# A change to a kernel

A Trainium2 kernel in raw Bass. Each change is traced through the code before it is run; then its result is given, and at the end why.

## The inputs

From the reference program:

~~~python
kernel_name = 'mk_macaron_d1_jaxref_r8_658e68'
_drawn_inputs = setup_inputs
def setup_inputs(seed: int=0):
    np.random.seed(seed)
    _w = jnp.asarray
    def _L0_attn_setup():
        import jax, jax.numpy as jnp
        import numpy as np
        D_MODEL = 128
        N_HEADS = 16
        HEAD_DIM = D_MODEL // N_HEADS
        SCALE = HEAD_DIM ** (-0.5)
        def apply_rotary(x):
            seq_len = x.shape[-2]
            freqs = 10000.0 ** (jnp.arange(0, HEAD_DIM, 2.0, dtype=jnp.float32) / HEAD_DIM)
            t = jnp.arange(seq_len, dtype=jnp.float32)
            angles = t[:, None] * freqs[None, :]
            sin = jnp.sin(angles)[None, None]
            cos = jnp.cos(angles)[None, None]
            x1, x2 = (x[..., ::2], x[..., 1::2])
            return jnp.concatenate([x1 * cos - x2 * sin, x2 * cos + x1 * sin], axis=-1)
        key = jax.random.key(seed)
        ks = jax.random.split(key, 5)
        B, T = (2, 256)
        std = D_MODEL ** (-0.5)
        return {'x': jax.random.normal(ks[0], (B, T, D_MODEL), dtype=jnp.float32), 'qkv_w': jax.random.normal(ks[1], (D_MODEL, 3 * D_MODEL), dtype=jnp.float32) * std, 'qkv_b': jnp.zeros((3 * D_MODEL,), dtype=jnp.float32), 'out_w': jax.random.normal(ks[2], (D_MODEL, D_MODEL), dtype=jnp.float32) * std, 'out_b': jnp.zeros((D_MODEL,), dtype=jnp.float32)}
    _L0_attn_in = _L0_attn_setup()
    def _L0_ffn_setup():
        import jax, jax.numpy as jnp
        import numpy as np
        B, T, C = (4, 256, 128)
        E, F, K = (8, 256, 2)
        key = jax.random.key(seed)
        k0, k1, k2, k3 = jax.random.split(key, 4)
        s = lambda d: 1.0 / np.sqrt(d)
        x = jax.random.normal(k0, (B, T, C), dtype=jnp.float32)
        Wr = jax.random.normal(k1, (E, C), dtype=jnp.float32) * s(C)
        W1 = jax.random.normal(k2, (E, 2 * F, C), dtype=jnp.float32) * s(C)
        W2 = jax.random.normal(k3, (E, C, F), dtype=jnp.float32) * s(F)
        return {'x': x, 'Wr': Wr, 'W1': W1, 'W2': W2}
    _L0_ffn_in = _L0_ffn_setup()
    _d = {'L0_attn_x': _L0_attn_in['x'], 'L0_attn_qkv_w': _L0_attn_in['qkv_w'], 'L0_attn_qkv_b': _L0_attn_in['qkv_b'], 'L0_attn_out_w': _L0_attn_in['out_w'], 'L0_attn_out_b': _L0_attn_in['out_b'], 'L0_ffn_Wr': _L0_ffn_in['Wr'], 'L0_ffn_W1': _L0_ffn_in['W1'], 'L0_ffn_W2': _L0_ffn_in['W2']}
    _x0 = _d['L0_attn_x']
    _d['L0_attn_x'] = jax.random.normal(jax.random.fold_in(jax.random.key(seed), 1), (4, 1024, 128), dtype=_x0.dtype)
    del _x0
    return _d
def setup_inputs(seed=0):
    import zlib
    import numpy as np
    out = dict(_drawn_inputs(seed))
    spreads = {'L0_attn_qkv_b': (0.0, 0.1), 'L0_attn_out_b': (0.0, 0.1)}
    factors = {}
    for name, (base, spread) in spreads.items():
        noise = np.random.default_rng([zlib.crc32(name.encode()), seed]).standard_normal(out[name].shape)
        drawn = base * np.exp(spread * noise) if base else spread * noise
        out[name] = jnp.asarray(drawn.astype(out[name].dtype))
    for name, factor in factors.items():
        out[name] = (out[name] * factor).astype(out[name].dtype)
    return out
~~~

## The kernel

This version passes the check below. Parts that the changes do not touch are left out, as marked.

~~~python
from contextlib import ExitStack
import numpy as np
import concourse.bass as bass
from concourse import mybir
F32 = mybir.dt.float32
BF16 = mybir.dt.bfloat16
F16 = mybir.dt.float16
U32 = mybir.dt.uint32
I32 = mybir.dt.int32
ALU = mybir.AluOpType
ACT = mybir.ActivationFunctionType
AX_X = mybir.AxisListType.X
P = 128
B, T, D = 4, 1024, 128
H, HD = 16, 8
E, F = 8, 256
N = B * T
EPS = 1e-5
BLK = 2 * F // P
X_SCALE = 2.0 ** 11
W_EXP = 14
TINY = 2.0 ** -99
SCALE = float(HD) ** -0.5
CH = 512
TPC = CH // P
NCH = N // CH
CPB = T // CH
NH = B * H
KB = T // P
PARTS = 3
K_PARTS = (0, 0, 0, 1, 1, 2)
Q_PARTS = (0, 1, 2, 0, 1, 0)
GROUPS = len(K_PARTS)
STACK = GROUPS * HD
STORED = 16 * GROUPS * 2
ROWS = STACK + PARTS
HALF = 64
QUARTERS = 4
QW = T // QUARTERS
VW = 32
PIECE = H * CH // P
QSLOTS = 4
LAG = 2
PSLOTS = 8
HALVES = 2 * KB
MT_AT = 10
OUT_AT = 6
COPY_AT = 3
SCORE_BANKS = (0, 1, 2)
OUT_BANK = 7
MAX_BANK = 3
FIRST_PAIRS = 3
FIRST_MT_AT = 4
W_GROUPS = ((0, 1), (1, 2), (2, 4), (4, 6), (6, 8))
W_DONE = [sum(4 + b - a for a, b in W_GROUPS if a <= e) for e in range(E)]
NEWTON = 3
def at_least(eng, sem, count):
    if isinstance(count, int) and count <= 0:
        return
    eng.wait_ge(sem, count)
# ... lines 61 to 86 left out
    def back(last, n):
        return last and (last[0], last[1] - n, last[2])
BANKS = Banks()
class Order:
    def __init__(self, eng, sem):
        self.eng, self.sem, self.base, self.k = eng, sem, 0, 0
    def start(self, base):
        self.base, self.k = base, 0
    def mark(self, ins):
        self.k += 1
        ins.then_inc(self.sem, 1)
    def wait(self):
        self.eng.wait_ge(self.sem, self.base + self.k)
    def then(self, ins):
        self.mark(ins)
        self.wait()
def steps(eng, count, per, body):
    rounds = count // per
    for u in range(per):
        body(0, u)
    with eng.Fori(1, rounds - 1) as r:
        for u in range(per):
            body(r, u)
    for u in range(per):
        body(rounds - 1, u)
def build(nc, x_in, qkv_w, qkv_b, v_b, out_w, out_b, wr_t, w1_in, w2_t, cos_t, sin_t, out):
    q_stack = nc.dram_tensor("q_stack", (NH, STACK, T), BF16).ap()
    k_stack = nc.dram_tensor("k_stack", (NH, STACK, T), BF16).ap()
    rdens = nc.dram_tensor("rdens", (NCH, 2, H, QW), F32).ap()
    o_parts = nc.dram_tensor("o_parts", (NH, P, QW), F32).ap()
    with ExitStack() as ctx:
        def sb(name, shape, dt=F32):
            return ctx.enter_context(nc.sbuf_tensor(name, shape, dt))
        def sem(name):
            return ctx.enter_context(nc.semaphore(name))
# ... lines 122 to 131 left out
        bqk = sb("bqk", [P, 2])
# ... lines 133 to 135 left out
        cos = sb("cos", [P, T])
        sin = sb("sin", [P, T])
# ... lines 138 to 140 left out
        X = sb("X", [P, N // P, D])
        V = sb("V", [P, B, H, KB, HD])
# ... lines 143 to 152 left out
        x2n = sb("x2n", [P, TPC, D])
        x2T = sb("x2T", [P, CH])
        logits = sb("logits", [P, TPC, E])
        top = sb("top", [P, TPC, 8])
        top_id = sb("top_id", [P, TPC, 8], U32)
        top_idf = sb("top_idf", [P, 2, TPC])
        gap = sb("gap", [P, TPC])
        tanh_gap = sb("tanh_gap", [P, TPC])
        wt = sb("wt", [P, 2, TPC])
        pick = sb("pick", [P, 2, TPC, E])
        rw = sb("rw", [P, 2, TPC, E])
        sg = sb("sg", [P, 2, CH])
        act = sb("act", [P, 2, 2, CH])
        rot = sb("rot", [P, 2, 2, CH])
        qf = sb("qf", [P, 2, CH])
        rest = sb("rest", [P, 2, CH])
        parts = sb("parts", [P, 2, PARTS, CH], BF16)
        Q_all = sb("Q", [P, QSLOTS // 2, T], BF16)
        K_all = sb("K", [P, QSLOTS // 2, T], BF16)
        Q = [Q_all[u // 2 * HALF:(u // 2 + 1) * HALF, u % 2, :] for u in range(QSLOTS)]
        K = [K_all[u // 2 * HALF:(u // 2 + 1) * HALF, u % 2, :] for u in range(QSLOTS)]
        probs = sb("probs", [P, PSLOTS, T])
        w1_rows = [probs[:, e // 2, e % 2 * 2 * F:(e % 2 + 1) * 2 * F].rearrange("p (k d) -> p k d", k=BLK)
                   for e in range(E)]
        vh = sb("vh", [P, 2, KB, VW])
        mx = sb("mx", [P, 2, KB])
        negm = sb("negm", [P, 2, KB])
        mparts = sb("mparts", [P, 2, PARTS, KB], BF16)
        mrow = sb("mrow", [PARTS * KB, 2, P], BF16)
        ot = sb("ot", [P, 2, QW])
        att = sb("att", [P, 2, CH])
        den = sb("den", [P, PIECE])
        rden_thin = sb("rden_thin", [P, PIECE])
        rden = sb("rden", [P, 2, CH])
        attn = sb("attn", [P, CH])
        ps = ctx.enter_context(nc.psum_tensor("ps", [P, 8, 512], F32))
        hid = [ps[:, 0, :], ps[:, 1, :], ps[:, 2, :], ps[:, 3, :]]
        ypsum = [ps[:, 4 + s, :].rearrange("p (t c) -> p t c", t=TPC) for s in range(2)]
        tpsum = ps[:, 6, :]
        qk_bank = [ps[:, 7, :], tpsum]
# ... lines 193 to 230 left out
        silu_done = sem("silu_done")
        act_ready = sem("act_ready")
        y_in_psum = sem("y_in_psum")
        acc_done = sem("acc_done")
        x2n_ready = sem("x2n_ready")
        x2T_in_psum = sem("x2T_in_psum")
        x2T_ready = sem("x2T_ready")
        qk_in_psum = sem("qk_in_psum")
        v_in_psum = sem("v_in_psum")
        v_ready = sem("v_ready")
        rot_ready = sem("rot_ready")
        rot_sum = sem("rot_sum")
        hi_ready = sem("hi_ready")
        rest_ready = sem("rest_ready")
        mid_ready = sem("mid_ready")
        lo_ready = sem("lo_ready")
        stored = [sem("q_stored"), sem("k_stored")]
        head_loaded = [sem(f"head_loaded{u}") for u in range(QSLOTS)]
        max_in_psum = sem("max_in_psum")
        max_read = sem("max_read")
        mparts_ready = sem("mparts_ready")
        mT_in_psum = sem("mT_in_psum")
        mrow_ready = sem("mrow_ready")
        mrow_loaded = [sem(f"mrow_loaded{u}") for u in range(QSLOTS)]
        vh_ready = sem("vh_ready")
# ... lines 256 to 270 left out
        def alone(eng):
            eng.sem_inc(waits_passed, 1)
        block = ctx.enter_context(nc.Block())
        @block.sync
        def _(sp):
            def load_x(c0, c1, done):
                sp.dma_start(X[:, TPC * c0:TPC * c1, :],
                             x_in[CH * c0:CH * c1, :].rearrange("(t p) d -> p t d", p=P)).then_inc(done, 16)
            def load_rows(e):
                sp.dma_start(w1_rows[e], w1_in[e].rearrange("(k p) c -> p k c", p=P)).then_inc(rows_loaded[e], 16)
            def load_w2(e):
                sp.dma_start(w2[:, e, :, :], w2_t[:, e, :, :]).then_inc(w2_loaded[e], 16)
            load_x(0, 1, x_loaded[0])
            load_rows(0)
            sp.dma_start(wr[:], wr_t).then_inc(router_loaded, 16)
            load_rows(1)
            load_x(1, 2, x_loaded[1])
            load_rows(2)
            for e in range(E):
                load_w2(e)
                if e + 3 < E:
                    load_rows(e + 3)
            load_x(2, NCH, x_loaded[2])
            for where, weight in ((wqkv[:], qkv_w), (bqk[:], qkv_b), (bv[:], v_b.to_broadcast((P, D))), (wo[:], out_w),
                                  (bo[:], out_b.to_broadcast((P, D))), (cos[:], cos_t), (sin[:], sin_t)):
                sp.dma_start(where, weight).then_inc(w_loaded, 16)
            def store_parts(r, u, only=(0, 1)):
                for w, stack, which in ((0, q_stack, Q_PARTS), (1, k_stack, K_PARTS)):
                    if w not in only:
                        continue
                    sp.wait_ge(lo_ready, 4 * r + 2 * u + w + 1)
                    for g, i in enumerate(which):
                        for a in range(2):
                            row = g * HD + a * HD // 2
                            dst = stack[bass.ds(r * H, H), row:row + HD // 2, u * CH:(u + 1) * CH]
                            sp.dma_start(dst, parts[a * HALF:(a + 1) * HALF, w, i, :]).then_inc(stored[w], 16)
            def load_head(r, u):
                n = QSLOTS * r + u
                at_least(sp, probs_used, KB * (n - QSLOTS + 1))
                for tile, stack in ((Q, q_stack), (K, k_stack)):
                    sp.dma_start(tile[u][0:STACK, :],
                                 stack[bass.ds(n, 1)].rearrange("n s t -> (n s) t")).then_inc(head_loaded[u], 16)
            for u in range(CPB):
                store_parts(0, u)
            with sp.Fori(1, NCH // CPB - 1) as r:
                for u in range(CPB):
                    store_parts(r, u)
            for w in range(2):
                sp.wait_ge(stored[w], STORED * (NCH - 2))
            sp.wait_ge(stacks_ready, 1)
            for u in range(3):
                load_head(0, u)
            store_parts(NCH // CPB - 1, 0)
            def load_mrow(r, u):
                n = QSLOTS * r + u
                sp.wait_ge(mrow_ready, n + 1)
                sp.dma_start(Q[u][STACK:ROWS, :].rearrange("p (t c) -> p t c", t=KB),
                             mrow[:, u % 2, :]).then_inc(mrow_loaded[u], 16)
            def store_o(r, u):
                n = QSLOTS * r + u
                sp.wait_ge(ot_ready, n + 1)
                sp.dma_start(o_parts[bass.ds(n, 1)].rearrange("n p q -> (n p) q"), ot[:, u % 2, :]).then_inc(ot_stored[u % 2], 16)
            def later(r, u, by):
                return r + (u + by) // QSLOTS, (u + by) % QSLOTS
            store_parts(NCH // CPB - 1, 1, only=(0,))
            load_mrow(0, 0)
            store_parts(NCH // CPB - 1, 1, only=(1,))
            for w in range(2):
                sp.wait_ge(stored[w], STORED * NCH)
            def head(r, u, load=True, rows=True):
                if load:
                    load_head(*later(r, u, 3))
                if not (isinstance(r, int) and r == 0 and u == 0):
                    store_o(*later(r, u, -1))
                if rows:
                    load_mrow(*later(r, u, 1))
            def load_den(r, u):
                c = CPB * r + u
                at_least(sp, den_inverted, c)
                for a in range(2):
                    src = o_parts[bass.ds(r * H, H), VW * (2 * u + a) + HD, :].rearrange("h (s q) -> h s q", q=PIECE)
                    sp.dma_start(den[a * HALF:(a + 1) * HALF, :], src).then_inc(den_loaded, 16)
            def load_att(r, u):
                c = CPB * r + u
                sp.wait_ge(den_inverted, c + 1)
                sp.dma_start(rdens[bass.ds(c, 1)].rearrange("c a h (s q) -> (c a h s) q", q=PIECE),
                             rden_thin[:]).then_inc(rden_stored, 16)
                at_least(sp, attn_ready, c - 1)
                alone(sp)
                sp.wait_ge(rden_stored, 16 * (c + 1))
                for a in range(2):
                    at = P // QUARTERS * (2 * u + a)
                    sp.dma_start(att[:, u, a * QW:(a + 1) * QW], o_parts[bass.ds(r * H, H), at:at + HD, :]).then_inc(att_loaded[u], 16)
                    thin = rdens[bass.ds(c, 1), a].rearrange("c h q -> (c h) q").unsqueeze(1).to_broadcast((H, HD, QW))
                    sp.dma_start(rden[:, u, a * QW:(a + 1) * QW], thin).then_inc(att_loaded[u], 16)
            for u in range(QSLOTS):
                head(0, u)
            with sp.Fori(1, NH // QSLOTS - 1) as r:
                for u in range(QSLOTS):
                    head(r, u)
            last = NH // QSLOTS - 1
            for s in range(2):
                sp.wait_ge(ot_stored[s], 16 * ((NH - QSLOTS - s) // 2))
            load_den(0, 0)
            for u in range(QSLOTS):
                head(last, u, load=u < 1, rows=u < 3)
                if u == 0:
                    load_att(0, 0)
                    load_den(0, 1)
            store_o(last, QSLOTS - 1)
            for s in range(2):
                sp.wait_ge(ot_stored[s], 16 * NH // 2)
            def store_out(c):
                sp.wait_ge(acc_done, E * (NCH + c + 1))
                row = c * CH
                sp.dma_start(out[bass.ds(row, CH), :].rearrange("(t p) d -> p t d", p=P),
                             X[:, bass.ds(c * TPC, TPC), :]).then_inc(out_stored, 16)
            load_att(0, 1)
            load_den(1, 0)
            def tail(r, u, att_ahead=True, den_ahead=True):
                if att_ahead:
                    load_att(r + 1, u)
                if den_ahead:
                    load_den(r + 1 + u, 1 - u)
                store_out(CPB * r + u)
# ... lines 396 to 404 left out
        def _(pool):
# ... lines 406 to 409 left out
            for e in range(E):
                seq.then(nc.gpsimd.memset(expert_id[:, e:e + 1], float(e)))
            nc.gpsimd.tensor_copy(identb[:], ident[:]).then_inc(consts_ready, 1)
            def qk_sum(c, w):
                z = 2 * c + w
                pool.wait_ge(rot_ready, z + 1)
                at_least(pool, mid_ready, z - 1)
                nc.gpsimd.tensor_tensor(qf[:, w, :], rot[:, w, 0, :], rot[:, w, 1, :], ALU.add).then_inc(rot_sum, 1)
            def qk_rest(c, w):
                z = 2 * c + w
                pool.wait_ge(rot_sum, z + 1)
                pool.wait_ge(hi_ready, z + 1)
                nc.gpsimd.tensor_tensor(rest[:, w, :], qf[:, w, :], parts[:, w, 0, :], ALU.subtract).then_inc(rest_ready, 1)
            def qk_lo(c, w):
                z = 2 * c + w
                pool.wait_ge(rest_ready, z + 1)
                pool.wait_ge(mid_ready, z + 1)
                nc.gpsimd.tensor_tensor(parts[:, w, 2, :], rest[:, w, :], parts[:, w, 1, :], ALU.subtract).then_inc(lo_ready, 1)
            def split(c):
                for w in range(2):
                    qk_sum(c, w)
                    qk_rest(c, w)
                    qk_lo(c, w)
# ... lines 433 to 435 left out
            seq.then(nc.gpsimd.memset(K_all[32:HALF, :, :], 1.0))
            nc.gpsimd.memset(K_all[HALF + 32:P, :, :], 1.0).then_inc(stacks_ready, 1)
            pool.wait_ge(stacks_ready, 1)
            with pool.Fori(1, NCH // CPB - 1) as r:
                for u in range(CPB):
                    split(CPB * r + u)
            split(NCH - 2)
            PER = 4
            order0 = seq.base + seq.k
            def max_parts(r, u):
                n = QSLOTS * r + u
                s = u % 2
                seq.start(PER * n + order0)
                pool.wait_ge(max_read, KB * (n + 1))
                at_least(pool, mT_in_psum, n - 1)
                alone(pool)
                seq.then(nc.gpsimd.tensor_scalar(negm[:, 0, :], mx[:, s, :], -1.0, None, ALU.mult))
                alone(pool)
                seq.then(nc.gpsimd.tensor_copy(mparts[:, s, 0, :], negm[:, 0, :]))
                seq.then(nc.gpsimd.tensor_tensor(negm[:, 1, :], negm[:, 0, :], mparts[:, s, 0, :], ALU.subtract))
                alone(pool)
                seq.then(nc.gpsimd.tensor_copy(mparts[:, s, 1, :], negm[:, 1, :]))
                nc.gpsimd.tensor_tensor(mparts[:, s, 2, :], negm[:, 1, :], mparts[:, s, 1, :], ALU.subtract).then_inc(mparts_ready, 1)
            def v_head(r, u):
                n = QSLOTS * r + u
                at_least(pool, probs_used, KB * (n - 1))
                alone(pool)
                nc.gpsimd.tensor_copy(vh[:, u % 2, :, 0:HD],
                                      V[:].rearrange("p b h k d -> p (b h) k d")[:, bass.ds(n, 1), :, :]
                                      .rearrange("p n k d -> p (n k) d")).then_inc(vh_ready, 1)
            pool.wait_ge(stacks_ready, 1)
            last_chunk = NCH - 1
            qk_sum(last_chunk, 0)
            qk_rest(last_chunk, 0)
            qk_lo(last_chunk, 0)
            qk_sum(last_chunk, 1)
            max_parts(0, 0)
            qk_rest(last_chunk, 1)
            qk_lo(last_chunk, 1)
            pool.wait_ge(v_ready, NCH)
            def head(r, u):
                if not (isinstance(r, int) and r == 0 and u == 0):
                    max_parts(r, u)
                v_head(r, u)
            for u in range(QSLOTS):
                head(0, u)
            with pool.Fori(1, NH // QSLOTS - 1) as r:
                for u in range(QSLOTS):
                    head(r, u)
            for u in range(QSLOTS):
                head(NH // QSLOTS - 1, u)
        @block.scalar
        def _(sc):
            def xT_copy(p, k, bank=tpsum):
                sc.wait_ge(xT_in_psum, p + 1)
                at_least(sc, logits_in_psum, p - 1)
                nc.scalar.activation(xnT[:, k, :], bank, ACT.Copy).then_inc(xnT_ready, 1)
                at_least(sc, value_in_psum, 2 * E * (p - 1))
                nc.scalar.activation(x_hi[:, k, :], bank, ACT.Copy, scale=X_SCALE).then_inc(x_hi_ready, 1)
            def scale_rows(e):
                sc.wait_ge(w_order, W_DONE[e])
                sc.wait_ge(rows_loaded[e], 16)
                at_least(sc, wT_in_psum, e - 1)
                for k in range(BLK):
                    last = nc.scalar.activation(w1_scaled[:, e % 2, k, :], w1_rows[e][:, k, :], ACT.Copy,
                                                scale=w_scale[:, e, k:k + 1])
                last.then_inc(w_scaled, 1)
            def w_hi_part(e):
                sc.wait_ge(wT_in_psum, e + 1)
                nc.scalar.activation(w1_hi[:, e, :], wpsum[min(e, 1)], ACT.Copy).then_inc(w_hi_ready, 1)
            def x2T_copy(c):
                sc.wait_ge(x2T_in_psum, c + 1)
                at_least(sc, v_in_psum, c)
                nc.scalar.activation(x2T[:], tpsum, ACT.Copy).then_inc(x2T_ready, 1)
            def hi_part(c, w):
                sc.wait_ge(rot_sum, 2 * c + w + 1)
                at_least(sc, stored[w], STORED * c)
                nc.scalar.activation(parts[:, w, 0, :], qf[:, w, :], ACT.Copy).then_inc(hi_ready, 1)
            def mid_part(c, w):
                sc.wait_ge(rest_ready, 2 * c + w + 1)
                nc.scalar.activation(parts[:, w, 1, :], rest[:, w, :], ACT.Copy).then_inc(mid_ready, 1)
            def tanh_of_gap(p):
                sc.wait_ge(gap_ready, p + 1)
                nc.scalar.activation(tanh_gap[:], gap[:], ACT.Tanh, scale=0.5).then_inc(tanh_ready, 1)
            def ffn_chunk(p, k, more, back, weights):
                for e in range(E):
                    for j in range(2):
                        a = 2 * (E * p + e) + j
                        sc.wait_ge(gate_in_psum, a + 1)
                        at_least(sc, act_ready, a - 1)
                        nc.scalar.activation(sg[:, j, :], hid[2 * j], ACT.Silu,
# ... lines 527 to 545 left out
            def ffn(p0, with_qkv):
                def chunk(c, u, more=True, back=True, weights=False):
                    ffn_chunk(p0 + c, u, more, c - 1 if back and with_qkv else None, weights)
                chunk(0, 0, back=False, weights=with_qkv)
                chunk(1, 1)
                with sc.Fori(1, NCH // CPB - 1) as r:
                    for u in range(CPB):
                        chunk(CPB * r + u, u)
                chunk(NCH - 2, 0)
                chunk(NCH - 1, 1, more=False)
            scale_rows(0)
            w_hi_part(0)
            xT_copy(0, 0)
            scale_rows(1)
            tanh_of_gap(0)
            ffn(0, True)
            x2T_copy(NCH - 1)
            hi_part(NCH - 1, 0)
            mid_part(NCH - 1, 0)
            hi_part(NCH - 1, 1)
            def mrow_copy(r, u, beside):
                n = QSLOTS * r + u
                sc.wait_ge(mT_in_psum, n + 1)
                if not (isinstance(r, int) and r == 0 and u < 2):
                    back = (u - 2) % QSLOTS
                    sc.wait_ge(mrow_loaded[back], 16 * (r + (1 if u >= 2 else 0)))
                nc.scalar.activation(mrow[:, u % 2, :], mpsum[beside], ACT.Copy).then_inc(mrow_ready, 1)
            def o_copy(r, u):
                n = QSLOTS * r + u
                sc.wait_ge(probs_used, KB * (n + 1))
                if not (isinstance(r, int) and r == 0 and u < 2):
                    sc.wait_ge(ot_stored[u % 2], 16 * (2 * r + u // 2))
                nc.scalar.activation(ot[:, u % 2, :], opsum[u], ACT.Copy).then_inc(ot_ready, 1)
            def head(r, u, more=True, first=False):
                n = QSLOTS * r + u
                for i in range(HALVES):
                    kb, j = i // 2, i % 2
                    if i == MT_AT and more:
                        mrow_copy(r + (u + 1) // QSLOTS, (u + 1) % QSLOTS, u)
                    sc.wait_ge(scores_in_psum, HALVES * n + i + 1)
                    if j == 0:
                        at_least(sc, probs_used, KB * (n - 1) + kb + 1)
                    nc.scalar.activation(probs[:, kb % PSLOTS, j * CH:(j + 1) * CH], score[u][i],
                                         ACT.Exp, scale=SCALE).then_inc(probs_ready, 1)
                    if i == COPY_AT and not first:
                        o_copy(r + (u - 1) // QSLOTS, (u - 1) % QSLOTS)
                    if i == 5 and not more:
                        xT_copy(NCH, 0, early_t)
            mrow_copy(0, 0, 0)
            mid_part(NCH - 1, 1)
            for u in range(QSLOTS):
                head(0, u, first=(u == 0))
            with sc.Fori(1, NH // QSLOTS - 1) as r:
                for u in range(QSLOTS):
                    head(r, u)
            for u in range(QSLOTS):
                head(NH // QSLOTS - 1, u, more=u < QSLOTS - 1)
            tanh_of_gap(NCH)
            o_copy(NH // QSLOTS - 1, QSLOTS - 1)
            ffn(NCH, False)
        @block.tensor
        def _(pe):
            def transposes(xs, bank=tpsum):
                for t in range(TPC):
                    last = nc.tensor.transpose(bank[:, t * P:(t + 1) * P], xs[:, t, :], ident[:])
                return last
            def x_transposes(p, k, rotated, bank=tpsum):
                pe.wait_ge(xn_ready, p + 1)
                at_least(pe, rot_ready, 2 * rotated)
                at_least(pe, x_lo_ready, p)
                transposes(xn[:, k, :, :], bank).then_inc(xT_in_psum, 1)
            def w_transposes(e):
                pe.wait_ge(w_scaled, e + 1)
                if e == 1:
                    pe.wait_ge(gap_ready, 1)
                if e > 1:
                    pe.wait_ge(w_lo_ready, e)
                for k in range(BLK):
                    last = nc.tensor.transpose(wpsum[min(e, 1)][:, k * P:(k + 1) * P], w1_scaled[:, e % 2, k, :], ident[:])
                last.then_inc(wT_in_psum, 1)
            def x2_transposes(c):
                pe.wait_ge(x2n_ready, c + 1)
                at_least(pe, rot_ready, 2 * c)
                transposes(x2n).then_inc(x2T_in_psum, 1)
            def q_or_k(c, w):
                pe.wait_ge(x2T_ready, c + 1)
                if not w:
                    at_least(pe, route_ready, c)
                nc.tensor.matmul(qk_bank[w], wqkv[:, w, :], x2T[:], start=True, stop=True).then_inc(qk_in_psum, 1)
            def values(c):
                pe.wait_ge(rot_ready, 2 * c + 1)
                for t in range(TPC):
                    last = nc.tensor.matmul(mpsum_all[:, t * P:(t + 1) * P], x2T[:, t * P:(t + 1) * P], wqkv[:, 2, :],
                                            start=True, stop=True)
                last.then_inc(v_in_psum, 1)
            def router(p, k, valued, bank=rpsum):
                pe.wait_ge(xnT_ready, p + 1)
                at_least(pe, v_ready, valued)
                at_least(pe, gap_ready, p)
                if isinstance(p, int) and p == 1:
                    pe.wait_ge(w_lo_ready, E)
                for t in range(TPC):
                    last = nc.tensor.matmul(bank[:, t, :], xnT[:, k, t * P:(t + 1) * P], wr[:], start=True, stop=True)
                last.then_inc(logits_in_psum, 1)
            def expert_out(m, e):
# ... lines 651 to 658 left out
            def out_projection(c, bank=tpsum):
                pe.wait_ge(attn_ready, c + 1)
                for t in range(TPC):
                    last = nc.tensor.matmul(bank[:, t * P:(t + 1) * P], attn[:, t * P:(t + 1) * P], wo[:], start=True, stop=True)
                last.then_inc(proj_in_psum, 1)
            def hidden(bank, e, at, k):
                for n, (w, x) in enumerate(((w1_hi, x_hi), (w1_hi, x_lo), (w1_lo, x_hi))):
                    last = nc.tensor.matmul(bank, w[:, e, at:at + P], x[:, k, :], start=(n == 0), stop=(n == 2))
                return last
            def first_max_scores(t):
                if t < 2:
                    pe.wait_ge(silu_done, 2 * E * NCH - 1 + t)
                    pe.wait_ge(act_ready, 2 * E * NCH - 1 + t)
                    pe.wait_ge(head_loaded[0], 32)
                elif t == 2:
                    pe.wait_ge(acc_done, E * NCH)
                at_least(pe, max_read, t - FIRST_PAIRS + 1)
                for j in range(2):
                    last = nc.tensor.matmul(first_maxps[t % FIRST_PAIRS][:, j, :], Q[0][0:STACK, t * P:(t + 1) * P],
                                            K[0][0:STACK, j * CH:(j + 1) * CH], start=True, stop=True)
                last.then_inc(max_in_psum, 1)
            def ffn_chunk(p, k, first, more, back, proj, loads, maxes=False):
                done = 0 if back is None else back + 1
                for e in range(E):
# ... lines 683 to 716 left out
            def ffn(p0, attended):
                def chunk(c, u, first=False, more=True, loads=False, maxes=False):
                    back = None if attended or first else c - 1
                    ffn_chunk(p0 + c, u, first, more, back, c + 1 if attended and more else None, loads, maxes)
                if not attended:
                    w_transposes(0)
                    x_transposes(p0, 0, 0)
                    router(p0, 0, 0)
                chunk(0, 0, first=True, loads=not attended)
                if not attended:
                    pe.wait_ge(w2_loaded[E - 1], 16)
                    pe.wait_ge(w_loaded, 16 * 7)
                chunk(1, 1)
                with pe.Fori(1, NCH // CPB - 1) as r:
                    for u in range(CPB):
                        chunk(CPB * r + u, u)
                chunk(NCH - 2, 0)
                chunk(NCH - 1, 1, more=False, maxes=not attended)
                if not attended:
                    first_max_scores(1)
                expert_out(E * (p0 + NCH) - 1, E - 1)
            pe.wait_ge(router_loaded, 16)
            pe.wait_ge(consts_ready, 1)
            ffn(0, False)
            for t in range(2, KB):
                if t == FIRST_PAIRS:
                    x2_transposes(NCH - 1)
                if t == FIRST_PAIRS + 1:
                    q_or_k(NCH - 1, 0)
                if t == 2 * FIRST_PAIRS + 1:
                    q_or_k(NCH - 1, 1)
                first_max_scores(t)
            values(NCH - 1)
            def operands(r, u):
                pe.wait_ge(head_loaded[u], 32 * (r + 1))
            def max_scores(r, u, i):
                t, half = i // 2, i % 2
                n = QSLOTS * r + u
                if half == 0:
                    pe.wait_ge(max_read, KB * n + t - 1)
                last = nc.tensor.matmul(maxps[t % 2][:, half, :], Q[u][0:STACK, t * P:(t + 1) * P],
                                        K[u][0:STACK, half * CH:(half + 1) * CH], start=True, stop=True)
                if half == 1:
                    last.then_inc(max_in_psum, 1)
            def bank_free(n, last):
                what, dn, i = last
                if what == "key":
                    at_least(pe, probs_ready, HALVES * (n + dn) + i + 1)
                elif what == "row":
                    pe.wait_ge(mrow_ready, n + dn + 2)
                else:
                    at_least(pe, ot_ready, n + dn + 1)
            def max_transpose(r, u, beside, first=False):
                n = QSLOTS * r + u
                pe.wait_ge(mparts_ready, n + 1)
                if not first:
                    bank_free(n - 1, BANKS.row_user[beside])
                nc.tensor.transpose(mpsum[beside], mparts[:, u % 2, :, :].rearrange("p i t -> p (i t)"),
                                    identb[:]).then_inc(mT_in_psum, 1)
            def key_scores(r, u, i, row):
# ... lines 777 to 782 left out
                nc.tensor.matmul(score[u][i], K[u][0:ROWS, kb * P:(kb + 1) * P],
                                 Q[u][0:ROWS, j * CH:(j + 1) * CH], start=True, stop=True).then_inc(scores_in_psum, 1)
            def weigh_values(r, u, kb):
                n = QSLOTS * r + u
                if kb == 0:
                    what, dn, i = BANKS.out_user[u]
                    assert (what, dn) == ("key", 0) and i >= 1
                    pe.wait_ge(probs_ready, HALVES * n + i + 1)
                    pe.wait_ge(vh_ready, n + 1)
                else:
                    pe.wait_ge(probs_ready, HALVES * n + 2 * kb + 2)
                for c in range(QUARTERS):
                    last = nc.tensor.matmul(opsum[u][VW * c:VW * (c + 1), :], vh[:, u % 2, kb, :],
                                            probs[:, kb % PSLOTS, c * QW:(c + 1) * QW],
                                            start=(kb == 0), stop=(kb == KB - 1), skip_group_check=True)
                last.then_inc(probs_used, 1)
            pe.wait_ge(max_read, KB)
            pe.wait_ge(head_loaded[1], 32)
            for i in range(HALVES):
                if i == FIRST_MT_AT:
                    max_transpose(0, 0, 0, first=True)
                max_scores(0, 1, i)
            pe.wait_ge(v_ready, NCH)
            operands(0, 2)
            def head(r, u, maxes=True, row=True, first=False, early=None, ahead=True):
                for i in range(HALVES):
                    kb, j = i // 2, i % 2
                    if i == HALVES - 1 and ahead:
                        operands(r + (u + 3) // QSLOTS, (u + 3) % QSLOTS)
                    if i == MT_AT and row:
                        max_transpose(r + (u + 1) // QSLOTS, (u + 1) % QSLOTS, u)
                    key_scores(r, u, i, row)
                    if maxes:
                        max_scores(r + (u + 2) // QSLOTS, (u + 2) % QSLOTS, i)
                    if j == 1 and kb >= LAG:
                        weigh_values(r, u, kb - LAG)
                    elif j == 1 and not first:
                        weigh_values(r + (u - 1) // QSLOTS, (u - 1) % QSLOTS, KB + kb - LAG)
                    if early == 0 and i == 5:
                        pe.wait_ge(max_read, KB * NH)
                        out_projection(0, early_t)
                    if early == 1 and i == 3:
                        x_transposes(NCH, 0, 0, early_t)
                    if early == 1 and i == 9:
                        router(NCH, 0, 0, early_r)
# ... lines 828 to 841 left out
        def _(dve):
            moment, rsqrt = Order(dve, moments_order), Order(dve, rsqrt_order)
            picks, weights = Order(dve, route_order), Order(dve, w_order)
            MOMENT_OPS = 2 * TPC
            RSQRT_OPS = 4 + 3 * NEWTON
            ROUTE_OPS = 2 * TPC + 6
            def tile_of(c, t):
                return bass.ds(c * TPC + t, 1)
            def flat(c, t):
                return X[:, tile_of(c, t), :].rearrange("p a d -> p (a d)")
            def moments(i, c, kind):
# ... lines 853 to 860 left out
                moment.wait()
            def inverse_std(i, first, last):
                rsqrt.start(i * RSQRT_OPS)
                v, h, y, w = (x[:, first:last + 1, :] for x in (var, half_var, rstd, tmp))
                rsqrt.then(nc.vector.tensor_scalar(v, mv[:, first:last + 1, :, 1], EPS, None, ALU.add))
                rsqrt.mark(nc.vector.tensor_scalar(h, v, -0.5, None, ALU.mult))
                rsqrt.then(nc.vector.tensor_scalar(w.bitcast(I32), v.bitcast(I32), 1, None, ALU.arith_shift_right))
                rsqrt.then(nc.vector.tensor_scalar(y.bitcast(I32), w.bitcast(I32), -1.0, float(0x5F3759DF),
                                                   ALU.mult, ALU.add))
                for _ in range(NEWTON):
                    rsqrt.then(nc.vector.tensor_tensor(w, y, y, ALU.mult))
                    rsqrt.then(nc.vector.tensor_tensor(w, w, h, ALU.mult))
                    rsqrt.then(nc.vector.scalar_tensor_tensor(out=y, in0=w, scalar=1.5, in1=y, op0=ALU.add, op1=ALU.mult))
                assert rsqrt.k == RSQRT_OPS, (rsqrt.k, RSQRT_OPS)
            def norm_apply(c, kind, to, ready):
                for t in range(TPC):
                    last = nc.vector.tensor_scalar(to[:, t, :], flat(c, t), mv[:, kind, t, 0:1], rstd[:, kind, t:t + 1],
                                                   ALU.subtract, ALU.mult)
                last.then_inc(ready, 1)
            def norm1(c, p, k):
                at_least(dve, xT_in_psum, p - 1)
                norm_apply(c, 0, xn[:, k, :, :], xn_ready)
            def norm2(c):
                at_least(dve, x2T_in_psum, c)
                norm_apply(c, 1, x2n, x2n_ready)
            def x_lo_part(p, k, bank=tpsum):
                dve.wait_ge(x_hi_ready, p + 1)
                at_least(dve, value_in_psum, 2 * E * (p - 1))
                nc.vector.scalar_tensor_tensor(out=x_lo[:, k, :], in0=bank, scalar=X_SCALE, in1=x_hi[:, k, :],
                                               op0=ALU.mult, op1=ALU.subtract).then_inc(x_lo_ready, 1)
            def row_scales(e0, e1):
                weights.start(W_DONE[e0 - 1] if e0 else 0)
# ... lines 893 to 906 left out
            def w_lo_part(e):
                dve.wait_ge(w_hi_ready, e + 1)
                nc.vector.tensor_tensor(w1_lo[:, e, :], wpsum[min(e, 1)], w1_hi[:, e, :], ALU.subtract).then_inc(w_lo_ready, 1)
            def find_top(p, bank=rpsum):
                picks.start(p * ROUTE_OPS)
# ... lines 912 to 916 left out
                picks.wait()
                nc.vector.tensor_tensor(gap[:], top[:, :, 0], top[:, :, 1], ALU.subtract).then_inc(gap_ready, 1)
                alone(dve)
                for t in range(TPC):
# ... lines 921 to 923 left out
            def route(p, k):
# ... lines 925 to 935 left out
                dve.wait_ge(route_ready, p + 1)
            def gated(f, e, weights=False):
                for j in range(2):
                    m = E * f + e
# ... lines 940 to 943 left out
                    nc.vector.scalar_tensor_tensor(out=act[:, e % 2, j, :], in0=hid[2 * j + 1],
                                                   scalar=unscale[:, e, j:j + 1], in1=sg[:, j, :],
                                                   op0=ALU.mult, op1=ALU.mult).then_inc(act_ready, 1)
                    if weights and j == 0:
                        w_lo_part(e + 1)
            def accumulate(m, e, c, k):
                dve.wait_ge(y_in_psum, m + 1)
                at_least(dve, acc_done, m)
                for t in range(TPC):
                    xt = X[:, tile_of(c, t), :].rearrange("p a d -> p (a d)")
                    last = nc.vector.scalar_tensor_tensor(out=xt, in0=ypsum[e % 2][:, t, :], scalar=rw[:, k, t, e:e + 1],
                                                          in1=xt, op0=ALU.mult, op1=ALU.add)
                last.then_inc(acc_done, 1)
            def invert_denominator(c):
                dve.wait_ge(den_loaded, 32 * (c + 1))
                at_least(dve, rden_stored, 16 * c)
                alone(dve)
                nc.vector.reciprocal(rden_thin[:], den[:]).then_inc(den_inverted, 1)
            def norm_attention(r, u):
                c = CPB * r + u
                dve.wait_ge(att_loaded[u], 64 * (r + 1))
                at_least(dve, proj_in_psum, c)
                nc.vector.tensor_tensor(attn[:], att[:, u, :], rden[:, u, :], ALU.mult).then_inc(attn_ready, 1)
            def add_attention(c, bank=tpsum):
                dve.wait_ge(proj_in_psum, c + 1)
                xs = X[:, bass.ds(c * TPC, TPC), :].rearrange("p t d -> p (t d)")
                nc.vector.tensor_tensor(xs, bank, xs, ALU.add).then_inc(add_order, 1)
                dve.wait_ge(add_order, c + 1)
            def rotate(c, u, w):
                z = 2 * c + w
                dve.wait_ge(qk_in_psum, z + 1)
                at_least(dve, rot_sum, z - 1)
                at = slice(u * CH, (u + 1) * CH)
                nc.vector.scalar_tensor_tensor(out=rot[:, w, 0, :], in0=qk_bank[w], scalar=bqk[:, w:w + 1],
                                               in1=cos[:, at], op0=ALU.add, op1=ALU.mult)
                for half in range(2):
                    src, dst = slice(half * HALF, (half + 1) * HALF), slice((1 - half) * HALF, (2 - half) * HALF)
                    last = nc.vector.scalar_tensor_tensor(out=rot[dst, w, 1, :], in0=qk_bank[w][src, :],
                                                          scalar=bqk[src, w:w + 1], in1=sin[src, at],
                                                          op0=ALU.add, op1=ALU.mult)
                last.then_inc(rot_ready, 1)
            def keep_values(c, b, u):
                dve.wait_ge(v_in_psum, c + 1)
                v_at = V[:, bass.ds(b, 1), :, u * TPC:(u + 1) * TPC, :].rearrange("p b h t d -> p t (b h) d")
                each = bv[:].rearrange("p (h d) -> p h d", h=H).unsqueeze(1).to_broadcast((P, TPC, H, HD))
                nc.vector.tensor_tensor(v_at, vpsum[:], each, ALU.add).then_inc(v_ready, 1)
            def add_bias(c):
                xs = X[:, bass.ds(c * TPC, TPC), :]
                nc.vector.tensor_tensor(xs, xs, bo[:].unsqueeze(1).to_broadcast((P, TPC, D)), ALU.add).then_inc(bias_added, 1)
            def tile_max(n, u, t, pair):
                dve.wait_ge(max_in_psum, KB * n + t + 1)
                nc.vector.tensor_reduce(mx[:, u % 2, t:t + 1], pair.rearrange("p a b -> p (a b)"), AX_X,
                                        ALU.max).then_inc(max_read, 1)
            def first_max(t):
                tile_max(0, 0, t, first_maxps[t % FIRST_PAIRS])
            def ffn_chunk(p0, r, u, first=False, more=True, route_now=True, ahead=True, maxes=False):
                c = CPB * r + u
                p, k = p0 + c, u
# ... lines 1002 to 1056 left out
            def ffn(p0):
                rounds = NCH // CPB
                ffn_chunk(p0, 0, 0, first=True, route_now=False)
                if p0 == 0:
                    dve.wait_ge(w_loaded, 16 * 7)
                ffn_chunk(p0, 0, 1)
                with dve.Fori(1, rounds - 1) as r:
                    for u in range(CPB):
                        ffn_chunk(p0, r, u)
                ffn_chunk(p0, rounds - 1, 0, ahead=False)
                ffn_chunk(p0, rounds - 1, 1, more=False, ahead=False, maxes=p0 == 0)
                if p0 == 0:
                    first_max(1)
                accumulate(E * (p0 + NCH) - 1, E - 1, NCH - 1, 1)
# ... lines 1071 to 1077 left out
            row_scales(*W_GROUPS[1])
            x_lo_part(0, 0)
            row_scales(*W_GROUPS[2])
            find_top(0)
            route(0, 0)
            ffn(0)
            last_chunk = NCH - 1
            dve.wait_ge(acc_done, E * NCH)
            moments(2 * NCH - 1, last_chunk, 1)
            inverse_std(NCH + 1, 1, 1)
            norm2(last_chunk)
            for t in range(2, KB):
                if t == FIRST_PAIRS + 1:
                    rotate(last_chunk, 1, 0)
                if t == 2 * FIRST_PAIRS + 1:
                    rotate(last_chunk, 1, 1)
                first_max(t)
            keep_values(last_chunk, B - 1, 1)
            def head_max(r, u):
                n = QSLOTS * r + u
                at_least(dve, mparts_ready, n - 1)
                for t in range(KB):
                    tile_max(n, u, t, maxps[t % 2])
            for u in range(1, QSLOTS):
                head_max(0, u)
            with dve.Fori(1, NH // QSLOTS - 1) as r:
                for u in range(QSLOTS):
                    head_max(r, u)
# ... lines 1106 to 1121 left out
_IN = ["x_in", "qkv_w", "qkv_b", "v_b", "out_w", "out_b", "wr_t", "w1_in", "w2_t", "cos_t", "sin_t"]
def rotary_tables():
    half = HD // 2
    freq = (np.float32(10000.0) ** (np.arange(0, HD, 2, dtype=np.float32) / np.float32(HD))).astype(np.float32)
    angle = (np.arange(T, dtype=np.float32)[None, :] * freq[:, None]).astype(np.float64)
    c, s = np.cos(angle).astype(np.float32), np.sin(angle).astype(np.float32)
    cos_t = np.tile(c, (2 * H, 1))
    sin_t = np.concatenate([np.tile(s, (H, 1)), np.tile(-s, (H, 1))])
    assert cos_t.shape == (H * 2 * half, T)
    return np.ascontiguousarray(cos_t), np.ascontiguousarray(sin_t)
def kernel(L0_attn_x, L0_attn_qkv_w, L0_attn_qkv_b, L0_attn_out_w, L0_attn_out_b, L0_ffn_Wr, L0_ffn_W1, L0_ffn_W2):
# ... lines 1133 to 1135 left out
    halves = np.concatenate([dims[:, ::2].ravel(), dims[:, 1::2].ravel()])
# ... lines 1137 to 1155 left out
    args = [nc.dram_tensor(name, arrays[name].shape, F32, kind="ExternalInput").ap() for name in _IN]
    out = nc.dram_tensor("out", (N, D), F32, kind="ExternalOutput").ap()
# ... lines 1158 to 1161 left out
~~~

## The check

Each version is built for the chip and then run in the instruction-level simulator with its race detector on. The run must end, and the outputs must be finite and agree with the reference within bounds. A version can fail by a data race, a semaphore race, a deadlock, NaN or inf, wrong values, a read of memory that it has not written, or a refusal by the build. The simulator fills memory that was never written with NaN and refuses most reads of bytes that still belong to an earlier tile. The race detector takes semaphore waits and drains, with what follows from them, as order. Queue order serves between TensorE's matmuls and transposes, except in the row-tile case below; on another engine it does not order a compute instruction's write after an earlier compute instruction's read, whatever the distance. It also counts as data races, when nothing orders them, two engines on one PSUM bank and 32-partition quadrant, reads included; two matmuls from different row tiles of one tiling mode into one bank and quadrant; and two Pool instructions in which different Q7 cores both read or both write the same 16 partitions, the cores being counted from each operand's start partition. A wait on an engine's compute instruction covers its earlier compute instructions. Most reads of SBUF or PSUM bytes last written under another tensor's name are refused, padding included.

## Change 1, to the kernel above

~~~diff
--- before.py
+++ after.py
@@ -167,6 +167,8 @@
         qf = sb("qf", [P, 2, CH])
         rest = sb("rest", [P, 2, CH])
         parts = sb("parts", [P, 2, PARTS, CH], BF16)
+        raw = rest
+        swapped = sb("swapped", [P, 2, CH])
         Q_all = sb("Q", [P, QSLOTS // 2, T], BF16)
         K_all = sb("K", [P, QSLOTS // 2, T], BF16)
         Q = [Q_all[u // 2 * HALF:(u // 2 + 1) * HALF, u % 2, :] for u in range(QSLOTS)]
@@ -240,6 +242,7 @@
         v_ready = sem("v_ready")
         rot_ready = sem("rot_ready")
         rot_sum = sem("rot_sum")
+        raw_ready = sem("raw_ready")
         hi_ready = sem("hi_ready")
         rest_ready = sem("rest_ready")
         mid_ready = sem("mid_ready")
@@ -294,13 +297,13 @@
             for where, weight in ((wqkv[:], qkv_w), (bqk[:], qkv_b), (bv[:], v_b.to_broadcast((P, D))), (wo[:], out_w),
                                   (bo[:], out_b.to_broadcast((P, D))), (cos[:], cos_t), (sin[:], sin_t)):
                 sp.dma_start(where, weight).then_inc(w_loaded, 16)
-            def store_parts(r, u, only=(0, 1)):
+            def store_parts(r, u, only=(0, 1), halves=(0, 1)):
                 for w, stack, which in ((0, q_stack, Q_PARTS), (1, k_stack, K_PARTS)):
                     if w not in only:
                         continue
                     sp.wait_ge(lo_ready, 4 * r + 2 * u + w + 1)
                     for g, i in enumerate(which):
-                        for a in range(2):
+                        for a in halves:
                             row = g * HD + a * HD // 2
                             dst = stack[bass.ds(r * H, H), row:row + HD // 2, u * CH:(u + 1) * CH]
                             sp.dma_start(dst, parts[a * HALF:(a + 1) * HALF, w, i, :]).then_inc(stored[w], 16)
@@ -332,11 +335,7 @@
                 sp.dma_start(o_parts[bass.ds(n, 1)].rearrange("n p q -> (n p) q"), ot[:, u % 2, :]).then_inc(ot_stored[u % 2], 16)
             def later(r, u, by):
                 return r + (u + by) // QSLOTS, (u + by) % QSLOTS
-            store_parts(NCH // CPB - 1, 1, only=(0,))
             load_mrow(0, 0)
-            store_parts(NCH // CPB - 1, 1, only=(1,))
-            for w in range(2):
-                sp.wait_ge(stored[w], STORED * NCH)
             def head(r, u, load=True, rows=True):
                 if load:
                     load_head(*later(r, u, 3))
@@ -365,6 +364,9 @@
                     sp.dma_start(rden[:, u, a * QW:(a + 1) * QW], thin).then_inc(att_loaded[u], 16)
             for u in range(QSLOTS):
                 head(0, u)
+                store_parts(NCH // CPB - 1, 1, only=(u // 2,), halves=(u % 2,))
+            for w in range(2):
+                sp.wait_ge(stored[w], STORED * NCH)
             with sp.Fori(1, NH // QSLOTS - 1) as r:
                 for u in range(QSLOTS):
                     head(r, u)
@@ -465,19 +467,29 @@
                                       .rearrange("p n k d -> p (n k) d")).then_inc(vh_ready, 1)
             pool.wait_ge(stacks_ready, 1)
             last_chunk = NCH - 1
-            qk_sum(last_chunk, 0)
+            def rotate_raw(w):
+                at = slice((CPB - 1) * CH, CPB * CH)
+                pool.wait_ge(raw_ready, w + 1)
+                z = 2 * last_chunk + w
+                nc.gpsimd.tensor_tensor(rot[:, w, 0, :], raw[:, w, :], cos[:, at], ALU.mult)
+                nc.gpsimd.tensor_tensor(rot[:, w, 1, :], swapped[:, w, :], sin[:, at], ALU.mult).then_inc(rot_ready, 1)
+                pool.wait_ge(rot_ready, z + 1)
+                nc.gpsimd.tensor_tensor(qf[:, w, :], rot[:, w, 0, :], rot[:, w, 1, :], ALU.subtract).then_inc(rot_sum, 1)
+            rotate_raw(0)
+            max_parts(0, 0)
+            rotate_raw(1)
             qk_rest(last_chunk, 0)
-            qk_lo(last_chunk, 0)
-            qk_sum(last_chunk, 1)
-            max_parts(0, 0)
-            qk_rest(last_chunk, 1)
-            qk_lo(last_chunk, 1)
             pool.wait_ge(v_ready, NCH)
             def head(r, u):
                 if not (isinstance(r, int) and r == 0 and u == 0):
                     max_parts(r, u)
                 v_head(r, u)
-            for u in range(QSLOTS):
+            head(0, 0)
+            head(0, 1)
+            qk_rest(last_chunk, 1)
+            qk_lo(last_chunk, 0)
+            qk_lo(last_chunk, 1)
+            for u in range(2, QSLOTS):
                 head(0, u)
             with pool.Fori(1, NH // QSLOTS - 1) as r:
                 for u in range(QSLOTS):
@@ -559,10 +571,18 @@
             scale_rows(1)
             tanh_of_gap(0)
             ffn(0, True)
+            def qk_copy(w):
+                sc.wait_ge(qk_in_psum, 2 * (NCH - 1) + w + 1)
+                sc.wait_ge(lo_ready, 2 * (NCH - 1))
+                nc.scalar.activation(raw[:, w, :], qk_bank[w], ACT.Identity, bias=bqk[:, w:w + 1])
+                for half in range(2):
+                    src, dst = slice(half * HALF, (half + 1) * HALF), slice((1 - half) * HALF, (2 - half) * HALF)
+                    last = nc.scalar.activation(swapped[dst, w, :], qk_bank[w][src, :], ACT.Identity, bias=bqk[src, w:w + 1])
+                last.then_inc(raw_ready, 1)
             x2T_copy(NCH - 1)
+            qk_copy(0)
+            qk_copy(1)
             hi_part(NCH - 1, 0)
-            mid_part(NCH - 1, 0)
-            hi_part(NCH - 1, 1)
             def mrow_copy(r, u, beside):
                 n = QSLOTS * r + u
                 sc.wait_ge(mT_in_psum, n + 1)
@@ -589,10 +609,15 @@
                                          ACT.Exp, scale=SCALE).then_inc(probs_ready, 1)
                     if i == COPY_AT and not first:
                         o_copy(r + (u - 1) // QSLOTS, (u - 1) % QSLOTS)
+                    if first and i == 3:
+                        hi_part(NCH - 1, 1)
+                    if first and i == 7:
+                        mid_part(NCH - 1, 0)
+                    if first and i == HALVES - 1:
+                        mid_part(NCH - 1, 1)
                     if i == 5 and not more:
                         xT_copy(NCH, 0, early_t)
             mrow_copy(0, 0, 0)
-            mid_part(NCH - 1, 1)
             for u in range(QSLOTS):
                 head(0, u, first=(u == 0))
             with sc.Fori(1, NH // QSLOTS - 1) as r:
@@ -632,8 +657,11 @@
                 if not w:
                     at_least(pe, route_ready, c)
                 nc.tensor.matmul(qk_bank[w], wqkv[:, w, :], x2T[:], start=True, stop=True).then_inc(qk_in_psum, 1)
-            def values(c):
-                pe.wait_ge(rot_ready, 2 * c + 1)
+            def values(c, last=False):
+                if last:
+                    pe.wait_ge(raw_ready, 1)
+                else:
+                    pe.wait_ge(rot_ready, 2 * c + 1)
                 for t in range(TPC):
                     last = nc.tensor.matmul(mpsum_all[:, t * P:(t + 1) * P], x2T[:, t * P:(t + 1) * P], wqkv[:, 2, :],
                                             start=True, stop=True)
@@ -746,7 +774,7 @@
                 if t == 2 * FIRST_PAIRS + 1:
                     q_or_k(NCH - 1, 1)
                 first_max_scores(t)
-            values(NCH - 1)
+            values(NCH - 1, last=True)
             def operands(r, u):
                 pe.wait_ge(head_loaded[u], 32 * (r + 1))
             def max_scores(r, u, i):
@@ -797,6 +825,7 @@
                                             start=(kb == 0), stop=(kb == KB - 1), skip_group_check=True)
                 last.then_inc(probs_used, 1)
             pe.wait_ge(max_read, KB)
+            pe.wait_ge(raw_ready, 2)
             pe.wait_ge(head_loaded[1], 32)
             for i in range(HALVES):
                 if i == FIRST_MT_AT:
@@ -1087,10 +1116,6 @@
             inverse_std(NCH + 1, 1, 1)
             norm2(last_chunk)
             for t in range(2, KB):
-                if t == FIRST_PAIRS + 1:
-                    rotate(last_chunk, 1, 0)
-                if t == 2 * FIRST_PAIRS + 1:
-                    rotate(last_chunk, 1, 1)
                 first_max(t)
             keep_values(last_chunk, B - 1, 1)
             def head_max(r, u):
~~~

### Trace

1. Hunks in order.
 - SBUF: `raw = rest` is an alias; `swapped` is new, [P,2,512] F32, 4 KiB per partition. Semaphore `raw_ready` is new.
 - SP: `store_parts` gains `halves`. The chunk 7 stores move from around `load_mrow(0, 0)` into the first four `head(0, u)` calls, and the `stored` wait follows those calls.
 - Pool: `rotate_raw(w)` replaces `qk_sum(7, w)`; `qk_rest` and `qk_lo` of chunk 7 are spread around heads 0 and 1.
 - ACT: `qk_copy(0/1)` reads banks 7 and 6; `hi_part(7,1)`, `mid_part(7,0)` and `mid_part(7,1)` move to i=3, 7, 15 of head 0.
 - PE: `values(7)` waits `raw_ready` 1, and a `raw_ready` 2 wait precedes `max_scores(0,1)`.
 - DVE: both `rotate(7,...)` calls are removed.

2. Does the alias destroy live data? `qk_copy` writes `rest[:, w, :]` after `sc.wait_ge(lo_ready, 2 * (NCH - 1))`, i.e. 14. The 14th increment is `qk_lo(6,1)`, the last Pool reader; it waited for `mid_ready` 14, so ACT's own readers are done too. Later, `qk_rest(7,0)` overwrites `rest[:,0]` after `pool.wait_ge(rot_sum, z + 1)` with 15. That increment sits on the subtract issued after the reads of `raw` and `swapped`, so it covers both. For w=1 the value is 16. No live value is lost.

3. Who fills `swapped`? Half 0 writes partitions 64-127 and half 1 writes 0-63, each at the full 512 columns. `raw_ready` is on the second, covering all three ACTIVATEs. `bqk[src]` starts on the same partitions as its PSUM input. ACT may read PSUM and write SBUF, and Pool touches only SBUF here, so the operands suit the Trainium skill's "PSUM — Partial Sum Buffer" rule that GpSimd cannot reach PSUM.

4. Are `bqk`, `cos` and `sin` loaded for the new readers? ACT waits `qk_in_psum` 15, an increment of a PE matmul issued after `pe.wait_ge(w_loaded, 16 * 7)`. Pool waits `raw_ready` from ACT. Both inherit the DMA completion.

5. Is the sign right? The old form was rot1[dst] = (q+b)[src]·sin[src], then an add. `sin_t` is s on the first 64 rows and -s on the last 64, with identical s, so sin[dst] = -sin[src]. The new product `swapped[dst]*sin[dst]` is the old one negated, and `ALU.subtract` restores it. The columns are `at` = 512:1024, matching u=1. Values agree.

6. Pool hazards in `rotate_raw`. `rot[:, w]` was last read by `qk_sum(6,w)`; `qk_rest(6,w)` waited `rot_sum` 13 and 14. `qf[:, w]` was read by `hi_part(6,w)`, covered by `hi_ready`, and by `qk_rest(6,w)`, covered by the `rest_ready` wait in `qk_lo(6,w)`. The subtract waits `rot_ready` 15 or 16, which covers both multiplies. All operands start at partition 0, so the Q7 cores keep the same partitions.

7. `rot_ready` now has two incrementing engines; can a wait be met by the wrong one? DVE supplies 1 to 14. Pool waited for 14 in `qk_sum(6,1)` before adding 15. PE's wait for 14 is in `x2_transposes(7)`, and Pool's 15 needs `raw_ready`, which needs `q_or_k(7,0)`, later on PE. The increments and waits are ordered.

8. PSUM banks. `qk_bank[0]` is bank 7 and `qk_bank[1]` is bank 6. `values(7)` writes `mpsum_all`, whose definition is left out; the old wait on `rot_ready` 15 and the normal chunk layout (hidden 0-3, y 4-5, tpsum 6) place it in bank 7. `raw_ready` 1 means ACT has finished bank 7. DVE's `keep_values` then reads bank 7 after `v_in_psum`, while of banks 6 and 7 ACT may read only bank 6. The DVE `first_max` reads use three pairs, which with the same layout leave 6 and 7 free.

9. Bank 6 formerly became free through DVE order: `max_read` 8 covered `rotate(7,1,1)`. That cover disappears with the calls. It is replaced by `pe.wait_ge(raw_ready, 2)` ahead of every `max_scores(0,1,i)` and `max_transpose(0,0,0)`. The wait covers ACT's reads of both banks.

10. Deadlock up to the first row. PE issues `q_or_k(7,0)` at t=4 and `q_or_k(7,1)` at t=7, needing `x2T_ready` 8 and DVE's `max_read`, neither behind `rotate_raw`. ACT does both copies, then `hi_part(7,0)` needs `rot_sum` 15 (Pool `rotate_raw(0)`, placed before `max_parts(0,0)`) and `stored[0]` 192*7. SP issued chunk 6's stores, needing `lo_ready` 13 and 14, before `load_mrow(0,0)`. Pool's `max_parts(0,0)` needs `max_read` 8, PE transposes at i=4, ACT copies, and SP loads the row. This proceeds.

11. Head 0. Pool runs `rotate_raw(1)`, then `qk_rest(7,0)` with `hi_ready` 15 met. `max_parts(0,1)` needs `max_read` 16 from PE's pre-loop and DVE. ACT at i=3 needs `rot_sum` 16 and `stored[1]` 192*7; at i=7, `rest_ready` 15; at i=10, `mT_in_psum` 2, fed by `mparts_ready` 2. Pool's `qk_rest(7,1)` needs `hi_ready` 16, from i=3. ACT at i=15 needs `rest_ready` 16, which Pool issues before `qk_lo(7,0)`. `v_head(0,1)` has threshold 0. No edge points back.

12. Does SP stall PE? After `head(0,0)`, SP waits `lo_ready` 15: Pool needs only `mid_ready` 15 from i=7. `head(0,0)` had already issued `load_head(0,3)`, which PE wants at i=15, and `load_mrow(0,1)`. Then `load_head(1,0)` needs `probs_used` 8, reached at i=3 of PE head 1, and PE wants it only at i=15 there. At u=2, after `load_mrow(0,3)`, SP waits `lo_ready` 16, from ACT i=15 of head 0. Pool reaches `max_parts(0,2)` after that same increment, while PE wants it at i=10 of head 1. The bank waits inside `key_scores` are partly left out, but this change only delays ACT at points with independent producers.

13. Store count and addresses. The four u values give (w, half) = (0,0), (0,1), (1,0), (1,1), six DMAs each: 12*16 = 192 per w, so `STORED * NCH` = 1536 is reached exactly. Are rows read too early? The stores go to heads 48-63. Loads issued before the wait reach only n=6, whose chunks 0 and 1 were stored long before. Batch 3 loads come after the wait.

14. `parts` overwrites: `hi_part(7,w)` waits for `stored[w]` of chunk 6. `mid_part(7,w)` and `qk_lo(7,w)` reach that wait through ACT's order and `rest_ready`/`mid_ready`. `qf[:,1]` stays intact until `hi_part(7,1)` and `qk_rest(7,1)`. In `values`, the parameter `last` is tested before the loop rebinds it.

15. Weighing: the riskiest new access is ACT's write of `raw`, aliasing `rest`, closed by `sc.wait_ge(lo_ready, 2 * (NCH - 1))`; next is bank 6's reuse, closed by `pe.wait_ge(raw_ready, 2)`. No fault was found in ordering, counts or sign. The forecast is a pass, with residual risk in the left-out bank tables.

Verdict before the run: it passes the check (chance of passing: 88 in 100).

### Result

The version passed the check. It also gave the right result on a Trainium2 chip.

## Why change 1 passed

A near version failed with a data race:

~~~text
PsumBankConflict: PSUM bank conflict (core 0): PE WRITE(ps) and the earlier Activation READ(ps) both use PSUM bank 6, partitions 0-31, and nothing orders them: the earlier instruction is Activation instruction #233 and engine PE is only synchronized with Activation instructions through #231.
Prior Instruction I-1852 : ACT Activation out=[dt.float32@swapped_set+66048:[[1024, 64], [1, 512]]] in=[dt.float32@ps_set+3072:[[4096, 64], [1, 512]], dt.float32@bqk_set+1:[[2, 64], [1, 1]], 1, 0] func=ActivationFunctionType.Identity 
[cut]
~~~

From that version to this one:

~~~diff
--- before.py
+++ after.py
@@ -826,4 +826,5 @@
                 last.then_inc(probs_used, 1)
             pe.wait_ge(max_read, KB)
+            pe.wait_ge(raw_ready, 2)
             pe.wait_ge(head_loaded[1], 32)
             for i in range(HALVES):
~~~

The easiest place to break is the reuse of bank 6 (`tpsum`, which is `qk_bank[1]`). In the old code DVE read it in `rotate(last_chunk, 1, 1)` before `first_max(7)`, so PE's `pe.wait_ge(max_read, KB)` covered the read. The change moves that read to ACT's `qk_copy(1)`, which `max_read` says nothing about. Only `pe.wait_ge(raw_ready, 2)` now holds PE's next writes behind it.

The near version lacks exactly that line. Its message names an ACT instruction with input at element 3072, which is bank 6 (6 × 512), and with scalar `bqk` +1. Its output is `swapped` +66048, which is partition 64, w = 1. This is the half 0 swap of `qk_copy(1)`, instruction #233. PE was synchronized only through #231, likely the last ACTIVATE of `qk_copy(0)`, reached by the `raw_ready` 1 wait in `values`. The message does not name the PE write; likely it belongs to `max_scores(0, 1, i)` or `max_transpose(0, 0, 0)`, whose banks are left out.

The deciding rule stands in the message and in the Trainium skill's "PSUM — Partial Sum Buffer": two engines must not touch one bank and 32-partition quadrant unordered. The increment sits on the last of the three ACTIVATEs, so count 2 covers all reads.

The trace in hindsight. The forecast was right. Step 9 decided it: it saw that `max_read` 8 used to cover `rotate(7,1,1)` and that `pe.wait_ge(raw_ready, 2)` replaces that cover, which the near version's message confirms. The recount gives 192 per chunk, 1536 in all, `lo_ready` 13 to 16, and `probs_used` 8 at i=3 of head 1, as written. Step 8 rested on left-out definitions of `mpsum_all` and `first_maxps`, and step 12 on the partly left-out `key_scores`; the simulator pass settles both for the checker, and the right chip result agrees.

To carry over. When a PSUM read moves from one engine to another, check that each later write to that bank is ordered after the new reader, because a count raised by the old reader's engine no longer covers it unless that engine had itself waited, directly or through others, for the new reader.
